# Reworking the tail of the expert loop: last two experts' down products, row statistics and reciprocal roots across PE, DVE and Pool

A Trainium2 kernel in raw Bass, reviewed for correctness before it was run.

## The reference

~~~python
import numpy as np
import jax
import jax.numpy as jnp
def _softmax(x, axis=-1):
    return jax.nn.softmax(x, axis=axis)
def _gelu(x):
    return jax.nn.gelu(x, approximate=True)
def _silu(x):
    return jax.nn.silu(x)
def _sigmoid(x):
    return jax.nn.sigmoid(x)
def _layernorm(x, axis=-1, eps=1e-05):
    m = jnp.mean(x, axis=axis, keepdims=True)
    v = jnp.var(x, axis=axis, keepdims=True)
    return (x - m) / jnp.sqrt(v + eps)
def _scatter_add(tgt, idx, src, axis=0):
    return tgt.at[idx].add(src)
def _segment_sum(src, seg, n):
    return jax.ops.segment_sum(src, seg, n)
kernel_name = 'mk_seq_postln_d1_jaxref_r4_702da6'
def setup_inputs(seed: int=0):
    np.random.seed(seed)
    _w = jnp.asarray
    def _L0_attn_setup():
        import jax, jax.numpy as jnp
        import numpy as np
        B, T, D = (4, 512, 256)
        def ste_sign(x):
            return jax.lax.stop_gradient(jnp.sign(x) - x) + x
        key = jax.random.key(seed)
        kx, kq, kk, kv = jax.random.split(key, 4)
        return {'x': jax.random.normal(kx, (B, T, D), dtype=jnp.float32), 'bv_q': jax.random.normal(kq, (D,), dtype=jnp.float32) * 0.02, 'bv_k': jax.random.normal(kk, (D,), dtype=jnp.float32) * 0.02, 'bv_v': jax.random.normal(kv, (D,), dtype=jnp.float32) * 0.02}
    _L0_attn_in = _L0_attn_setup()
    def _L0_ffn_setup():
        import math
        import jax, jax.numpy as jnp
        import numpy as np
        CAPACITY_FACTOR = 1.25
        key = jax.random.key(seed)
        ks = jax.random.split(key, 5)
        B, S, H, F, E = (4, 1024, 256, 256, 32)
        scale_in = 1.0 / math.sqrt(H)
        scale_mid = 1.0 / math.sqrt(F)
        return {'x': jax.random.normal(ks[0], (B, S, H), dtype=jnp.float32), 'w_router': jax.random.normal(ks[1], (H, E), dtype=jnp.float32) * scale_in, 'w_gate': jax.random.normal(ks[2], (E, H, F), dtype=jnp.float32) * scale_in, 'w_up': jax.random.normal(ks[3], (E, H, F), dtype=jnp.float32) * scale_in, 'w_down': jax.random.normal(ks[4], (E, F, H), dtype=jnp.float32) * scale_mid}
    _L0_ffn_in = _L0_ffn_setup()
    _d = {'L0_attn_x': _L0_attn_in['x'], 'L0_attn_bv_q': _L0_attn_in['bv_q'], 'L0_attn_bv_k': _L0_attn_in['bv_k'], 'L0_attn_bv_v': _L0_attn_in['bv_v'], 'L0_ffn_w_router': _L0_ffn_in['w_router'], 'L0_ffn_w_gate': _L0_ffn_in['w_gate'], 'L0_ffn_w_up': _L0_ffn_in['w_up'], 'L0_ffn_w_down': _L0_ffn_in['w_down']}
    _x0 = _d['L0_attn_x']
    _d['L0_attn_x'] = jax.random.normal(jax.random.fold_in(jax.random.key(seed), 1), (4, 2048, 256), dtype=_x0.dtype)
    del _x0
    return _d
def reference(L0_attn_x, L0_attn_bv_q, L0_attn_bv_k, L0_attn_bv_v, L0_ffn_w_router, L0_ffn_w_gate, L0_ffn_w_up, L0_ffn_w_down):
    def _L0_attn_ref(x, bv_q, bv_k, bv_v):
        import jax, jax.numpy as jnp
        import numpy as np
        B, T, D = (4, 512, 256)
        def ste_sign(x):
            return jax.lax.stop_gradient(jnp.sign(x) - x) + x
        d = x.shape[-1]
        scale = d ** (-0.5)
        bq = ste_sign(bv_q)
        bk = ste_sign(bv_k)
        bv = ste_sign(bv_v)
        Q = ste_sign(x * bq)
        K = ste_sign(x * bk)
        V = x * bv
        scores = jnp.einsum('btd,bsd->bts', Q, K) * scale
        t = x.shape[1]
        causal = jnp.tril(jnp.ones((t, t), dtype=bool))
        scores = jnp.where(causal, scores, -jnp.inf)
        attn = jax.nn.sigmoid(scores * 4.0)
        attn = jnp.where(causal, attn, 0.0)
        return jnp.einsum('bts,bsd->btd', attn, V)
    def _L0_ffn_ref(x, w_router, w_gate, w_up, w_down):
        import math
        import jax, jax.numpy as jnp
        import numpy as np
        CAPACITY_FACTOR = 1.25
        B, S, H = x.shape
        E = w_gate.shape[0]
        T = B * S
        C = int(math.ceil(CAPACITY_FACTOR * T / E))
        xt = x.reshape(T, H)
        logits = xt @ w_router
        probs = jax.nn.softmax(logits, axis=-1)
        top1 = jnp.argmax(probs, axis=-1)
        gate = jnp.take_along_axis(probs, top1[:, None], axis=1)[:, 0]
        onehot = jax.nn.one_hot(top1, E, dtype=jnp.int32)
        pos = jnp.cumsum(onehot, axis=0)[jnp.arange(T), top1] - 1
        accepted = pos < C
        slot = jnp.where(accepted, top1 * C + pos, E * C)
        buf = jnp.zeros((E * C + 1, H), dtype=x.dtype).at[slot].set(xt)
        buf = buf[:E * C].reshape(E, C, H)
        g = jnp.einsum('ech,ehf->ecf', buf, w_gate)
        u = jnp.einsum('ech,ehf->ecf', buf, w_up)
        y = jnp.einsum('ecf,efh->ech', jax.nn.silu(g) * u, w_down)
        out_tok = y.reshape(E * C, H)[jnp.clip(slot, 0, E * C - 1)]
        out_tok = jnp.where(accepted[:, None], out_tok * gate[:, None], 0.0)
        return (xt + out_tok).reshape(B, S, H)
    x = L0_attn_x
    x = _layernorm(x + _L0_attn_ref(x, L0_attn_bv_q, L0_attn_bv_k, L0_attn_bv_v), axis=-1)
    x = _layernorm(x + _L0_ffn_ref(x, L0_ffn_w_router, L0_ffn_w_gate, L0_ffn_w_up, L0_ffn_w_down), axis=-1)
    return x
_drawn_inputs = setup_inputs
def setup_inputs(seed=0):
    import zlib
    import numpy as np
    out = dict(_drawn_inputs(seed))
    spreads = {}
    factors = {}
    for name, (base, spread) in spreads.items():
        noise = np.random.default_rng([zlib.crc32(name.encode()), seed]).standard_normal(out[name].shape)
        drawn = base * np.exp(spread * noise) if base else spread * noise
        out[name] = jnp.asarray(drawn.astype(out[name].dtype))
    for name, factor in factors.items():
        out[name] = (out[name] * factor).astype(out[name].dtype)
    return out
~~~

## The kernel before

This version passed the check below.

Parts that the change does not touch are left out, as marked.

~~~python
from contextlib import ExitStack
import numpy as np
import concourse.bass as bass
from concourse import mybir
ALU = mybir.AluOpType
ACT = mybir.ActivationFunctionType
AX_X = mybir.AxisListType.X
F32 = mybir.dt.float32
F32R = mybir.dt.float32r
BF16 = mybir.dt.bfloat16
U32 = mybir.dt.uint32
P = 128
EPS = 1e-5
MASKED = -30000.0
SKIP = 65536.0
NOBODY = 1 << 20
GT = 4
GQ = GT * P
WRING = 5
SB = 4
PV = SB
SUM = {0: (4, 4), 1: (13, 13), 2: (23, 24), 3: (40, 41)}
ROWS = {0: 5, 1: 13, 2: 24, 3: 41}
STATS = {3: 1, 0: 6, 1: 17, 2: 25}
NORM = {3: (6, 6, 7, 7), 0: (10, 11, 11, 11), 1: (21, 22, 23, 23), 2: (30, 31, 31, 32)}
TURN = {3: 5, 0: 11, 1: 20, 2: 29}
COPY = {3: 9, 0: 14, 1: 23, 2: 33}
ROUTE = {3: 6, 0: 12, 1: 24, 2: 30}
LCOPY = {3: 9, 0: 16, 1: 28, 2: 34}
LTURN = {3: 6, 0: 13, 1: 26, 2: 31}
PICK = {3: 9, 0: 16, 1: 29, 2: 33}
COUNT = {3: 8, 0: 17, 1: 28, 2: 34}
EXPS = {3: 14, 0: 18, 1: 31, 2: 35}
PLACE = {3: 11, 0: 20, 1: 30, 2: 38}
GATE = {3: (14, 15), 0: (18, 19), 1: (30, 30), 2: (37, 39)}
AHEAD = (0, 1)
SIGN = {2: 0, 3: 17, 0: 25, 1: 37}
PREP = {2: 6, 3: 17, 0: 35, 1: 36}
QUERY = {2: 7, 3: 20, 0: 26, 1: 39}
KEY = {1: (1, 3), 2: (8, 10), 3: (26, 27), 0: (31, 33)}
VHIGH = {2: 13, 3: 26, 0: 34, 1: 39}
def kernel_body(nc, x, bv_q, bv_k, bv_v, w_router, w_gate, w_up, w_down, out):
    B, T, D = x.shape
    E, _, F = w_gate.shape
    NT = B * T // P
    NG = T // GQ
    DC, FC = D // P, F // P
    N_TOK = B * T
    CAP = -(-5 * N_TOK // (4 * E))
    ROW = D + 2
    CT = -(-CAP // P)
    CFULL = CAP // P
    CREST = CAP - CFULL * P
    SLOTS = E * CAP
    ZR = 2
    assert NG == 4 and DC == 2 and FC == 2 and NT == 64 and CREST > 0 and E == 32
    STEPS = [(g, j) for g in range(NG) for j in range(GT * g + GT)]
    OFF = [0, 4, 12, 24]
    NS = len(STEPS)
    END = [OFF[g] + GT * g + GT for g in range(NG)]
    U = 4
    assert (E - 4) % U == 0
    out_rows = out.rearrange("b t d -> (b t) d")
    buf = nc.dram_tensor("expert_rows", [SLOTS, ROW], F32)
    buf_rows = buf.ap()
    with ExitStack() as ctx:
        def sb(name, shape, dt):
            return ctx.enter_context(nc.sbuf_tensor(name, shape, dt))
        def sem(name):
            return ctx.enter_context(nc.semaphore(name))
        ps = ctx.enter_context(nc.psum_tensor("ps", [P, 8, 512], F32))
# ... lines 72 to 113 left out
        UR = 2 * U
        raw = xall[:, 0:6 * UR, :].rearrange("p (s k) f -> p s k f", k=6)
        WK = 5
        w_h, w_l = (v_hl[:, n, 0:WK * 3, :].rearrange("p (s k) f -> p s k f", s=3) for n in range(2))
        r_flat = hl_ring[:, :, :, :].rearrange("p a r t -> p (a r t)")
        XN = DC * 2 * CAP
        x_h, x_l = (r_flat[:, n * 2 * XN:(n + 1) * 2 * XN].rearrange("p (s k t) -> p s k t", s=2, t=2 * CAP)
                    for n in range(2))
        HN = FC * CAP
        act_s = a_buf[:, 0:HN].rearrange("p (k t) -> p k t", k=FC)
        act_h = sb("act_h", [P, 2, CAP], F32)
        act_r = sb("act_r", [P, 2, 2, CFULL * P], F32R)
        act_q = sb("act_q", [P, U, CREST], F32)
        xs = sb("xs", [P, U, CT, ROW], F32)
        zero = xs[:, 0, :, :].rearrange("p a w -> p (a w)")[:, 0:ZR * ROW]
        RO = CT * ROW
# ... lines 130 to 135 left out
        zst = sb("zst", [P, CT, 6], F32)
        zmv = sb("zmv", [P, 3, CT, 2], F32)
        zrs = sb("zrs", [P, 3, 4, CT], F32)
        zq = sb("zq", [P, 5, CT], F32)
        NIDS = 2 * U
# ... lines 141 to 197 left out
        slot_ready = sem("slot_ready")
        tok_step = sem("tok_step")
        alone_ready = sem("alone_ready")
        alone_out = [sem(f"alone_out{i}") for i in range(2)]
        scattered = [sem(f"scattered{i}") for i in range(2)]
        raw_in = [sem(f"raw_in{i}") for i in range(UR)]
        xs_in = [sem(f"xs_in{i}") for i in range(U)]
        rest_in = [sem(f"rest_in{i}") for i in range(U)]
        xs_turned = sem("xs_turned")
        xh_ready = sem("xh_ready")
        xl_ready = sem("xl_ready")
        xh_first = sem("xh_first")
        wh_ready = sem("wh_ready")
        wl_ready = sem("wl_ready")
        silu_ready = sem("silu_ready")
        hr_ready = sem("hr_ready")
        hp_ready = sem("hp_ready")
        hh_ready = sem("hh_ready")
        hl_ready = sem("hl_ready")
        h_ready = sem("h_ready")
        gu_done = sem("gu_done")
        y_done = sem("y_done")
        z_step = sem("z_step")
        zst_step = sem("zst_step")
        zmv_clear = sem("zmv_clear")
        zmv_ready = sem("zmv_ready")
        zr_step = sem("zr_step")
        zrs_ready = sem("zrs_ready")
        zq_step = sem("zq_step")
        root_ready = sem("root_ready")
        os_first = sem("os_first")
        ids_in = [sem(f"ids_in{i}") for i in range(NIDS)]
        os_ready = sem("os_ready")
        os_out = [sem(f"os_out{i}") for i in range(3)]
        def atleast(eng, s, value, settle=False):
            if isinstance(value, int) and value <= 0:
                return
            if settle and not isinstance(value, int):
                value = eng.to_reg(value)
                eng.wait_ge(consts, 11)
            eng.wait_ge(s, value)
        block = ctx.enter_context(nc.Block(no_gpsimd_drain=True))
        M0, M1 = 6, 7
        RN = 8
        logits = ps[:, M0, 0:GT * E].rearrange("p (i e) -> p i e", e=E)
        own_pos, over = (ps[:, M0, (GT + n) * E:(GT + n) * E + GT] for n in range(2))
        def x1_by_act(G, tiles):
            return G * GT + (min(tiles, GT // 2) if isinstance(G, int) and G == B * NG - 1 else tiles)
        def tiles_of(e):
            return range(CFULL + e % 2)
        def tiles_to(e):
            return (2 * CFULL + 1) * (e // 2) + CFULL * (e % 2)
        def stored(e):
            return 16 * sum(len(tiles_of(o)) for o in range(e % 3, e + 1, 3))
        def turned_cols(e):
            return (e % 2) * CAP, (e % 2) * CAP + CAP
        def sums(e, t):
            if e == E - 1 and t == 1:
                return ps[:, 0, 0:D]
            return ps[:, 6 + t // 2, (t % 2) * D:(t % 2 + 1) * D]
        def rest_cols(e):
            return (0, CREST) if e % 2 else (CFULL * P, CAP)
        def own_cols(e):
            return (CREST, CAP) if e % 2 else (0, CFULL * P)
        def cols(k):
            g, j = STEPS[k]
            return g, j, max(0, j - GT * g) * P
        @block.sync
        def _(sp):
# ... lines 267 to 294 left out
            for b in range(1, B):
                G = (b - 1) * NG
# ... lines 297 to 320 left out
            def load_xs(e):
                rows = buf_rows[e * CAP:e * CAP + CFULL * P, :]
                sp.dma_start(xs[:, e % U, 0:CFULL, :], rows.rearrange("(i p) w -> p i w", p=P))\
                    .then_inc(xs_in[e % U], 16)
            def load_ids(e):
                o = e % NIDS
                sp.dma_start(ids[:, o, 0:CFULL],
                             buf_rows[e * CAP:e * CAP + CFULL * P, D + 1:D + 2].bitcast(U32)
                             .rearrange("(i p) w -> p (i w)", p=P), allow_slow_non_contiguous=True).then_inc(ids_in[o], 16)
                if e % 2:
                    for h in range(2):
                        rows = buf_rows[(e - 1 + h) * CAP + CFULL * P:(e + h) * CAP, D + 1:D + 2].bitcast(U32)
                        sp.dma_start(ids[h * CREST:(h + 1) * CREST, o, CFULL:CT], rows,
                                     allow_slow_non_contiguous=True).then_inc(ids_in[o], 16)
            def load_rest(m):
                for h in range(2):
                    e = 2 * m + h
                    sp.dma_start(xs[h * CREST:(h + 1) * CREST, m % U, CFULL, :],
                                 buf_rows[e * CAP + CFULL * P:(e + 1) * CAP, :]).then_inc(rest_in[m % U], 16)
            last = (B - 1) * NG
            for e in range(U, UR):
# ... lines 342 to 347 left out
            load_xs(0)
            sp.dma_start(xs[CREST:2 * CREST, 0, CFULL, :], buf_rows[CAP + CFULL * P:2 * CAP, :]).then_inc(rest_in[0], 16)
            load_xs(1)
            store_alone(last + NG - 1, (NG - 1) % 2)
# ... lines 352 to 375 left out
        def _(pool):
# ... lines 377 to 385 left out
            g_.memset(onesb[:, :], 1.0).then_inc(consts, 1)
            g_.memset(mhalf[:, :], -0.5).then_inc(consts, 1)
            g_.memset(mone[:, :], -1.0).then_inc(consts, 1)
            g_.memset(spare[:, :], 0.0).then_inc(consts, 1)
            g_.memset(eps4[:, :], EPS / 4).then_inc(consts, 1)
            pool.wait_ge(consts_step, 4)
            for m in (ident, identb):
# ... lines 393 to 412 left out
            def rstd(G, par):
# ... lines 414 to 417 left out
                var = mv[:, :, 1]
                g_.tensor_scalar(small[:, 0, :], var, EPS, None, ALU.add).then_inc(rstd_step, 1)
                g_.tensor_tensor(small[:, 6, :], mv[:, :, 0], mone[:, :], ALU.mult).then_inc(rstd_step, 1)
                atleast(pool, rstd_step, base + 2, settle=True)
                g_.tensor_tensor(small[:, 1, :], small[:, 0, :], mhalf[:, :], ALU.pow).then_inc(rstd_step, 1)
                atleast(pool, rstd_step, base + 3, settle=True)
                g_.tensor_tensor(small[:, 7, :], small[:, 6, :], small[:, 1, :], ALU.mult).then_inc(rstd_step, 1)
# ... lines 425 to 427 left out
                atleast(pool, rstd_step, base + 6, settle=True)
                g_.tensor_scalar(small[:, 4, :], small[:, 3, :], EPS / 4, None, ALU.add).then_inc(rstd_step, 1)
                atleast(pool, rstd_step, base + 7, settle=True)
                g_.tensor_tensor(small[:, 5, :], small[:, 4, :], mhalf[:, :], ALU.pow).then_inc(rstd_step, 1)
            def rows_alone(G, half, par):
                atleast(pool, rstd_step, G * RN + RN, settle=True)
# ... lines 434 to 438 left out
            def token_numbers(G, par):
                g_.tensor_copy(xrow[:, par, :, D + 1].bitcast(U32), tok[:, :]).then_inc(tok_step, 1)
                atleast(pool, tok_step, G * 2 + 1, settle=True)
                g_.tensor_scalar(tok[:, :], tok[:, :], float(GQ), None, ALU.add).then_inc(tok_step, 1)
                atleast(pool, tok_step, G * 2 + 2, settle=True)
            def scatter(G, par):
# ... lines 445 to 501 left out
            last = (B - 1) * NG
            def second_rstd(R, n):
                e, p = R * U + n, n % 2
                ct, q = CFULL + p, e % 3
                pool.wait_ge(zmv_ready, tiles_to(e + 1))
                g_.tensor_scalar(zrs[:, q, 0, 0:ct], zmv[:, q, 0:ct, 1], EPS / 4, None, ALU.add).then_inc(zr_step, 1)
                g_.tensor_tensor(zrs[:, q, 3, 0:ct], zmv[:, q, 0:ct, 0], mone[:, 0:ct], ALU.mult).then_inc(zr_step, 1)
                pool.wait_ge(zr_step, 3 * e + 2)
                g_.tensor_tensor(zrs[:, q, 1, 0:ct], zrs[:, q, 0, 0:ct], mhalf[:, 0:ct], ALU.pow)\
                    .then_inc(zr_step, 1)
                pool.wait_ge(zr_step, 3 * e + 3)
                g_.tensor_tensor(zrs[:, q, 2, 0:ct], zrs[:, q, 3, 0:ct], zrs[:, q, 1, 0:ct], ALU.mult)\
                    .then_inc(zrs_ready, 1)
            def store(R, n, tiles):
                e, p = R * U + n, n % 2
                pool.wait_ge(ids_in[e % NIDS], 16 * (1 + 2 * p) * (e // NIDS + 1))
                for t in tiles:
# ... lines 519 to 523 left out
                        pool.wait_ge(os_ready, tiles_to(e) + t)
                    g_.indirect_dma_start(
                        out=out_rows, out_offset=bass.IndirectOffsetOnAxis(ap=ids[:, e % NIDS, t:t + 1], axis=0),
                        in_=o_s[e % 3][:, t, :], in_offset=None, bounds_check=N_TOK - 1,
                        oob_is_err=False).then_inc(os_out[e % 3], 16)
            rstd(last + 3, 1)
            scatter(last + 2, 0)
            pool.wait_ge(x1_ready, x1_by_act(last + 3, GT))
            pool.wait_ge(x1_late, GT // 2)
            token_numbers(last + 3, 1)
            scatter(last + 3, 1)
            rows_alone(last + 3, 2 * B - 1, 1)
            def turn(R, n):
                if n >= 3:
                    store(R, n - 3, range(1))
                if n >= 2:
                    second_rstd(R, n - 2)
                if n >= 3:
                    store(R, n - 3, tiles_of(n - 3)[1:])
            turn(0, 0)
            turn(0, 1)
            turn(0, 2)
            for par in range(2):
                pool.wait_ge(alone_out[par], 16 * B * NG // 2)
            for R in range((E - 4) // U):
                for n in range(3, 3 + U):
                    turn(R, n)
            RL = (E - 4) // U
            turn(RL, 3)
            store(RL, 1, range(1))
            second_rstd(RL, 2)
            store(RL, 1, tiles_of(1)[1:])
            store(RL, 2, tiles_of(2))
            store(RL, 3, tiles_of(3))
            for o in range(E - 3, E):
                pool.wait_ge(os_out[o % 3], stored(o))
        @block.scalar
        def _(act):
            s_ = nc.scalar
            for n, v in enumerate((bv_q, bv_k)):
                act.dma_start(bvec[:, n, :], v.rearrange("(c p) -> p c", p=P),
                              allow_slow_non_contiguous=True).then_inc(bvec_in, 16)
            act.wait_ge(consts, 11)
            s_.activation(spare[:, :], spare[:, :], ACT.Sigmoid).then_inc(table_ready, 1)
            def signs(b, q):
                act.wait_ge(x_in[q], (b + 1) * 16)
                if b > 0:
                    atleast(act, qt_in, 16 * ((b - 1) * NG + q))
                atleast(act, sgn_turned, min(b * NG + q, NG))
                s_.activation(sgn[:, :, :, :].rearrange("p c i d -> p i c d"),
                              xall[:, bass.ds(b * (T // P) + GT * q, GT), :].rearrange("p i (c d) -> p i c d", d=P),
                              ACT.Sign)\
                    .then_inc(sgn_ready, 1)
            def values_high(b, q):
                act.wait_ge(vs_ready, b * NG + q + 1)
                atleast(act, pv_done, (b - 1) * NS + OFF[3] + GT * q + GT)
                s_.activation(v_hl[:, 0, GT * q:GT * q + GT, :], v_f32, ACT.Copy).then_inc(vh_ready, 1)
            def weights(b, k):
                g, j, lo = cols(k)
                n = b * NS + k
                act.wait_ge(scores_ready, n + 1)
# ... lines 585 to 615 left out
            def batch(b, first, last):
                for k in range(NS):
# ... lines 618 to 644 left out
                    if last and k in (NS - 4, NS - 2):
                        act.wait_ge(pv_done, (B - 1) * NS + OFF[3] + 2 * WK)
                        high_weights(0, (k - NS + 4) // 2)
            for tiles, landed, done in ((slice(0, GT // 2), x_half, sgn_half), (slice(GT // 2, GT), x_in[0], sgn_ready)):
                act.wait_ge(landed, 16)
                s_.activation(sgn[:, :, tiles, :].rearrange("p c i d -> p i c d"),
# ... lines 651 to 670 left out
            for par in range(2):
                act.wait_ge(scattered[par], 16 * GT * B * NG // 2)
            act.dma_start(xs[0:CREST, 0, CFULL, :], buf_rows[CFULL * P:CAP, :]).then_inc(rest_in[0], 16)
            def high_x(R, n):
                e, p = R * U + n, n % 2
# ... lines 676 to 690 left out
            def high_hidden(R, n):
# ... lines 692 to 694 left out
                atleast(act, y_done, tiles_to(e - 1) if e > 1 else 0)
                s_.activation(act_q[:, e % U, :], ps[:, 3, slice(*rest_cols(e))], ACT.Copy).then_inc(hr_ready, 1)
                s_.activation(act_r[:, p, 0, :], ps[:, 3, lo:hi], ACT.Copy).then_inc(hh_ready, 1)
            def second_norm(R, n):
                e, p = R * U + n, n % 2
                act.wait_ge(zrs_ready, e + 1)
                q = e % 3
                if e >= 3:
                    act.wait_ge(os_out[q], stored(e - 3))
                for t in tiles_of(e)[e == E - 1:]:
                    s_.activation(o_s[q][:, t, :], z[:, q, t, :], ACT.Identity,
                                  bias=zrs[:, q, 2, t:t + 1], scale=zrs[:, q, 1, t:t + 1]).then_inc(os_ready, 1)
            def turn(R, n, ahead=True):
                if ahead and n >= 1:
                    high_weights(R, n + 1)
# ... lines 710 to 725 left out
            RL = (E - 4) // U
# ... lines 727 to 731 left out
            act.wait_ge(zmv_ready, tiles_to(E))
            s_.activation(zq[:, 1, :], zmv[:, (E - 1) % 3, :, 1], ACT.Sqrt, bias=eps4[:, 0:1]).then_inc(root_ready, 1)
            second_norm(RL, 3)
        @block.tensor
        def _(pe):
# ... lines 737 to 814 left out
            def counts(G):
# ... lines 816 to 823 left out
                mm(logits, onesb[:, :], rows[:, GT, :].unsqueeze(1).broadcast_to([P, GT, E]), start=False, stop=True,
                   skip_group_check=True).then_inc(counts_done, 1)
            def batch(b, first, last):
                for k in range(NS):
# ... lines 828 to 840 left out
                    for g in (3, 0, 1, 2):
                        if g == 3 and first:
                            continue
                        G = (b - 1 if g == 3 else b) * NG + g
# ... lines 845 to 878 left out
            G = B * NG - 1
# ... lines 880 to 896 left out
            def turn_x(R, n):
# ... lines 898 to 902 left out
                for c in range(DC):
                    for t in range(CFULL):
                        last = nc.tensor.transpose(ps[:, c, t * P:(t + 1) * P], xs[:, e % U, t, c * P:(c + 1) * P],
                                                   ident[:, :])
                if e % 2 == 0:
                    pe.wait_ge(rest_in[m % U], 32 * (m // U + 1))
                    for c in range(DC):
                        last = nc.tensor.transpose(ps[:, c, CFULL * P:CT * P], xs[:, m % U, CFULL, c * P:(c + 1) * P],
                                                   ident[:, :])
                last.then_inc(xs_turned, 1)
            def gate_up(R, n, f):
                e, p = R * U + n, n % 2
                if f == 0:
                    pe.wait_ge(wl_ready, e + 1)
                    pe.wait_ge(xh_ready, e + 1)
                    if e == 0:
                        pe.wait_ge(xh_first, 1)
                lo, hi = turned_cols(e)
                xh, xl = (x[:, e // 2 % 2, :, lo:hi] for x in (x_h, x_l))
                for u in range(2):
                    if u == 0:
                        atleast(pe, silu_ready, FC * (e - 1) + f + 1 if e > 0 else 0)
                    else:
                        atleast(pe, hl_ready if f == 0 else h_ready, e)
                    o = ps[:, 2 + 2 * f + u, 0:CAP]
                    for c in range(DC):
                        wh = w_h[:, e % 3, 2 * u + c, f * P:(f + 1) * P]
                        wl = w_l[:, e % 3, 2 * u + c, f * P:(f + 1) * P]
                        mm(o, wh, xh[:, c, :], start=(c == 0), stop=False)
                        mm(o, wl, xh[:, c, :], start=False, stop=False)
                if f == 0:
                    pe.wait_ge(xl_ready, e + 1)
                for u in range(2):
                    o = ps[:, 2 + 2 * f + u, 0:CAP]
                    for c in range(DC):
                        wh = w_h[:, e % 3, 2 * u + c, f * P:(f + 1) * P]
                        last = mm(o, wh, xl[:, c, :], start=False, stop=(c == DC - 1))
                last.then_inc(gu_done, 1)
            def down(R, n):
                e, s, p = R * U + n, (R * U + n) % UR, n % 2
                pe.wait_ge(hl_ready, e + 1)
                pe.wait_ge(h_ready, e + 1)
                pe.wait_ge(raw_in[s], 48 * (e // UR + 1))
                atleast(pe, z_step, tiles_to(e))
                wh, wl = w_h[:, e % 3, 4, :], w_l[:, e % 3, 4, :]
                lo, hi = own_cols(e)
                for t in range(CFULL):
                    o = sums(e, t)
                    at, ah = slice(t * P, t * P + P), slice(lo + t * P, lo + t * P + P)
                    mm(o, act_r[:, p, 0, at], wh, start=(t == 0 or e == E - 1), stop=False, skip_group_check=True)
                    mm(o, act_r[:, p, 0, at], wl, start=False, stop=False, skip_group_check=True)
                    mm(o, act_r[:, p, 1, at], wh, start=False, stop=False, skip_group_check=True)
                    last = mm(o, act_h[:, p, ah], raw[:, s, 5, :], start=False, stop=True, skip_group_check=True)
                    last.then_inc(y_done, 1)
                if p == 1:
                    pe.wait_ge(hr_ready, e + 1)
                    for f in range(FC):
                        for m in (e - 1, e):
                            rows = slice((m % 2) * CREST, (m % 2) * CREST + CREST)
                            h = act_q[:, m % U, :] if f == 0 else act_h[:, m % 2, slice(*rest_cols(m))]
                            last = mm(ps[rows, 7, 0:D], h, raw[:, m % UR, 4 + f, :], start=(f == 0), stop=(f == FC - 1),
                                      skip_group_check=True)
                    last.then_inc(y_done, 1)
            def turn(R, n, ahead=True):
                gate_up(R, n, 0)
                if ahead:
                    turn_x(R, n + 1)
                if n >= 1:
                    down(R, n - 1)
                gate_up(R, n, 1)
            pe.wait_ge(below_ready, B * NG)
            pe.wait_ge(slot_ready, B * NG)
            pe.wait_ge(zmv_clear, 1)
            turn_x(0, 0)
            keep_warm(2, bank=M0)
            turn(0, 0)
            turn(0, 1)
            for R in range((E - 4) // U):
                for n in range(2, 2 + U):
                    turn(R, n)
            RL = (E - 4) // U
            turn(RL, 2)
            turn(RL, 3, ahead=False)
            down(RL, 3)
        @block.vector
        def _(dve):
            v_ = nc.vector
            dve.wait_ge(bvec_in, 32)
            v_.tensor_scalar(bneg[:, :, :], bvec[:, :, :], 0.0, None, ALU.is_lt).then_inc(bias_step, 1)
            dve.wait_ge(bias_step, 1)
            v_.scalar_tensor_tensor(out=bsgn[:, :, :], in0=bvec[:, :, :], scalar=0.0, in1=bneg[:, :, :],
# ... lines 994 to 997 left out
            dve.wait_ge(bv_row_in, 16)
            v_.tensor_scalar(bv_neg[:, :], bv_row[:, :], 0.0, None, ALU.is_lt).then_inc(bias_step, 1)
            dve.wait_ge(bias_step, 2)
            v_.scalar_tensor_tensor(out=bv_row[:, :], in0=bv_row[:, :], scalar=0.0, in1=bv_neg[:, :],
# ... lines 1002 to 1009 left out
            def keys(b, q, c):
                if b == 0:
                    dve.wait_ge(qt_ready, q + 1)
                else:
                    dve.wait_ge(qt_in, 16 * ((b - 1) * NG + q + 1))
                v_.tensor_scalar(k_t[:, c, q * GQ:(q + 1) * GQ], q_t[:, q, c, :], qk_sgn[:, c:c + 1], None, ALU.mult)\
                    .then_inc(kt_ready, 1)
            def low(b, k):
# ... lines 1018 to 1025 left out
            def residual(G, i, done, par):
                dve.wait_ge(pv_done, done)
                atleast(dve, x1_ready, (G - 1) * GT)
                v_.tensor_tensor(res[par][:, i:i + 2, :], ps[:, PV + i // 2, :].rearrange("p (i d) -> p i d", d=D),
                                 xall[:, bass.ds(G * GT + i, 2), :], ALU.add).then_inc(res_ready, 2)
            def row_statistics(G, i, par):
                dve.wait_ge(res_ready, G * GT + i + 2)
# ... lines 1033 to 1040 left out
            SN = 7
# ... lines 1042 to 1062 left out
            def place(G, par):
# ... lines 1064 to 1066 left out
                with nc.allow_low_precision("whole numbers up to 64 are exact"):
                    v_.tensor_reduce(hot[:, 1 - G % 2, GT, :], hot[:, G % 2, :, :].rearrange("p i e -> p e i"), AX_X,
                                     ALU.add).then_inc(seen_ready, 1)
                dve.wait_ge(pos_read, G + 1)
                v_.tensor_reduce(own_pos, pm[:, :, :], AX_X, ALU.add).then_inc(route_step, 1)
                dve.wait_ge(route_step, base + 1)
                v_.tensor_scalar(over, own_pos, CAP + 0.5, SKIP, ALU.is_gt, ALU.mult).then_inc(route_step, 1)
                v_.scalar_tensor_tensor(out=rt[:, 0, :], in0=topd[:, :], scalar=-float(CAP), in1=own_pos,
                                        op0=ALU.mult, op1=ALU.add).then_inc(route_step, 1)
                dve.wait_ge(route_step, base + 3)
                v_.scalar_tensor_tensor(out=slot[:, par, :], in0=rt[:, 0, :], scalar=E * CAP - 1.0, in1=over,
                                        op0=ALU.add, op1=ALU.add).then_inc(slot_ready, 1)
            def gate(G, par, part):
                if part == 0:
# ... lines 1081 to 1086 left out
                dve.wait_ge(gate_step, 3 * G + 2)
                v_.tensor_reduce(rt[:, 1, :], quot[:, :, :], AX_X, ALU.add).then_inc(gate_step, 1)
                dve.wait_ge(gate_step, 3 * G + 3)
                v_.reciprocal(xrow[:, par, :, D], rt[:, 1, :]).then_inc(gate_ready, 1)
            def place_and_gate(G, par):
# ... lines 1092 to 1094 left out
                dve.wait_ge(exp_ready, 1)
                v_.tensor_reduce(rt[:, 1, :], quot[:, :, :], AX_X, ALU.add).then_inc(gate_step, 1)
                dve.wait_ge(pos_read, G + 1)
                v_.tensor_reduce(own_pos, pm[:, :, :], AX_X, ALU.add).then_inc(route_step, 1)
                dve.wait_ge(gate_step, 3 * G + 1)
                v_.tensor_scalar(rt[:, 1, :], rt[:, 1, :], 2.0, None, ALU.mult).then_inc(gate_step, 1)
                dve.wait_ge(route_step, base + 1)
                v_.tensor_scalar(over, own_pos, CAP + 0.5, SKIP, ALU.is_gt, ALU.mult).then_inc(route_step, 1)
                v_.scalar_tensor_tensor(out=rt[:, 0, :], in0=topd[:, :], scalar=-float(CAP), in1=own_pos,
                                        op0=ALU.mult, op1=ALU.add).then_inc(route_step, 1)
                dve.wait_ge(gate_step, 3 * G + 2)
                v_.reciprocal(xrow[:, par, :, D], rt[:, 1, :]).then_inc(gate_ready, 1)
                dve.wait_ge(route_step, base + 3)
                v_.scalar_tensor_tensor(out=slot[:, par, :], in0=rt[:, 0, :], scalar=E * CAP - 1.0, in1=over,
                                        op0=ALU.add, op1=ALU.add).then_inc(slot_ready, 1)
            def low_weights(R, n):
                e, s, p = R * U + n, (R * U + n) % UR, n % 2
# ... lines 1112 to 1116 left out
            def batch(b, first, last):
                for k in range(NS):
# ... lines 1119 to 1137 left out
                    for g in (3, 0, 1, 2):
                        if g == 3 and first:
                            continue
                        G = (b - 1 if g == 3 else b) * NG + g
# ... lines 1142 to 1159 left out
            v_.tensor_copy(q_t[:, 0, 1, :], turned).then_inc(qt_ready, 1)
            v_.tensor_scalar(k_t[:, 1, 0:GQ], turned, qk_sgn[:, 1:2], None, ALU.mult).then_inc(key_first, 1)
            dve.wait_ge(vs_first, 1)
            v_.tensor_copy(v_hl[:, 0, 0:1, :], v_f32[:, 0:1, :]).then_inc(vh_first, 1)
# ... lines 1164 to 1170 left out
            G = B * NG - 1
# ... lines 1172 to 1187 left out
            place_and_gate(G, 1)
            v_.memset(zmv[:, :, :, :], 0.0).then_inc(zmv_clear, 1)
            dve.wait_ge(zmv_clear, 1)
            dve.wait_ge(scattered[1], 16 * GT * B * NG // 2)
            low_weights(0, 0)
            low_weights(0, 1)
            def low_x(R, n):
                e, p = R * U + n, n % 2
                dve.wait_ge(xh_ready, e + 1)
                atleast(dve, gu_done, FC * (e - 2))
                w = CFULL * P + P if p == 0 else CFULL * P
                lo = 0 if p == 0 else 2 * CAP - w
                v_.tensor_tensor(x_l[:, e // 2 % 2, :, lo:lo + w], ps[:, 0:DC, 0:w],
                                 x_h[:, e // 2 % 2, :, lo:lo + w].bitcast(F32), ALU.subtract).then_inc(xl_ready, 1)
            def hidden(R, n, f):
# ... lines 1203 to 1207 left out
                else:
                    atleast(dve, y_done, tiles_to(e if p == 0 else e - 1))
                    v_.tensor_tensor(act_h[:, p, :], act_s[:, f, :], up, ALU.mult).then_inc(h_ready, 1)
            def low_hidden(R, n):
                e, p = R * U + n, n % 2
                lo, hi = own_cols(e)
                dve.wait_ge(hh_ready, e + 1)
                v_.tensor_tensor(act_r[:, p, 1, :], ps[:, 3, lo:hi], act_r[:, p, 0, :].bitcast(F32),
                                 ALU.subtract).then_inc(hl_ready, 1)
            def z_statistics(e, t):
                dve.wait_ge(z_step, tiles_to(e) + t + 1)
                v_.bn_stats(zst[:, t, :], z[:, e % 3, t, :]).then_inc(zst_step, 1)
            def combine(R, n, between=None):
                e, p = R * U + n, n % 2
                m, q = e // 2, e % 3
                atleast(dve, os_ready, tiles_to(e - 2) if e >= 3 else 0)
                dve.wait_ge(xs_in[e % U], 16 * (e // U + 1))
                if p == 1:
                    dve.wait_ge(rest_in[m % U], 32 * (m // U + 1))
                for t in tiles_of(e):
                    rows = xs[:, m % U if t == CFULL else e % U, t, :]
                    dve.wait_ge(y_done, tiles_to(e) + (t + 1 if t == CFULL or e == E - 1 else CFULL))
                    v_.scalar_tensor_tensor(out=z[:, q, t, :], in0=sums(e, t),
                                            scalar=rows[:, D:D + 1], in1=rows[:, 0:D],
                                            op0=ALU.mult, op1=ALU.add).then_inc(z_step, 1)
                    if e == E - 1:
                        z_statistics(e, t)
                    elif t > 0 and between is None:
                        z_statistics(e, t - 1)
                if between is not None:
                    between()
                    z_statistics(e, 0)
                if e < E - 1:
                    z_statistics(e, tiles_of(e)[-1])
                atleast(dve, zrs_ready, e - 2)
                for t in tiles_of(e):
                    dve.wait_ge(zst_step, tiles_to(e) + t + 1)
                    v_.bn_aggr(zmv[:, q, t, :], zst[:, t, :]).then_inc(zmv_ready, 1)
            def turn(R, n, ahead=True):
                hidden(R, n, 0)
                if ahead and n >= 1:
                    low_weights(R, n + 1)
                if ahead:
                    low_x(R, n + 1)
                low_hidden(R, n)
                if n % 2 == 1:
                    combine(R, n - 1, between=lambda: hidden(R, n, 1))
                    return
                if n >= 1:
                    combine(R, n - 1)
                hidden(R, n, 1)
            dve.wait_ge(xs_turned, 1)
            v_.tensor_copy(x_h[:, 0, 1, 0:CT * P], ps[:, 1, 0:CT * P]).then_inc(xh_first, 1)
            dve.wait_ge(xh_first, 1)
            low_x(0, 0)
            turn(0, 0)
            turn(0, 1)
            for R in range((E - 4) // U):
                for n in range(2, 2 + U):
                    turn(R, n)
            RL = (E - 4) // U
            turn(RL, 2)
            turn(RL, 3, ahead=False)
            combine(RL, 3)
            dve.wait_ge(zmv_ready, tiles_to(E))
            v_.tensor_scalar(zq[:, 0, :], zmv[:, (E - 1) % 3, :, 1], EPS / 4, None, ALU.add).then_inc(zq_step, 1)
            dve.wait_ge(root_ready, 1)
            v_.reciprocal(zq[:, 2, :], zq[:, 1, :]).then_inc(zq_step, 1)
            dve.wait_ge(zq_step, 2)
            v_.tensor_tensor(zq[:, 3, :], zq[:, 2, :], zq[:, 0, :], ALU.mult).then_inc(zq_step, 1)
            dve.wait_ge(zq_step, 3)
            v_.scalar_tensor_tensor(out=zq[:, 4, :], in0=zq[:, 3, :], scalar=-0.5, in1=zq[:, 2, :],
                                    op0=ALU.mult, op1=ALU.mult).then_inc(zq_step, 1)
            dve.wait_ge(zq_step, 4)
            v_.scalar_tensor_tensor(out=zrs[:, (E - 1) % 3, 1, :], in0=zq[:, 4, :], scalar=1.5, in1=zq[:, 2, :],
                                    op0=ALU.add, op1=ALU.mult).then_inc(zq_step, 1)
            dve.wait_ge(zq_step, 5)
            dve.wait_ge(os_out[(E - 1) % 3], stored(E - 4))
            v_.tensor_scalar(o_s[(E - 1) % 3][:, 0, :], z[:, (E - 1) % 3, 0, :], zmv[:, (E - 1) % 3, 0, 0:1],
                             zrs[:, (E - 1) % 3, 1, 0:1], ALU.subtract, ALU.mult).then_inc(os_first, 1)
            v_.scalar_tensor_tensor(out=zrs[:, (E - 1) % 3, 2, :], in0=zmv[:, (E - 1) % 3, :, 0], scalar=-1.0,
                                    in1=zrs[:, (E - 1) % 3, 1, :],
                                    op0=ALU.mult, op1=ALU.mult).then_inc(zrs_ready, 1)
_INS = ["L0_attn_x", "L0_attn_bv_q", "L0_attn_bv_k", "L0_attn_bv_v", "L0_ffn_w_router", "L0_ffn_w_gate",
        "L0_ffn_w_up", "L0_ffn_w_down"]
_OUTS = [((4, 2048, 256), "float32")]
def kernel(**inputs):
    import numpy as _np
    import concourse.bacc as _bacc
    from concourse import mybir as _mybir
    from concourse.bass_utils import run_bass_kernel_spmd as _run
    nc = _bacc.Bacc("TRN2", target_bir_lowering=False, num_devices=1)
    arrays, args = {}, []
    for name in _INS:
        a = _np.ascontiguousarray(inputs[name])
        arrays[f"in_{name}_dram"] = a
        args.append(nc.dram_tensor(f"in_{name}_dram", a.shape, _mybir.dt.from_np(a.dtype), kind="ExternalInput").ap())
    for i, (shape, dtype) in enumerate(_OUTS):
        dt = _mybir.dt.from_np(_np.dtype(dtype))
        args.append(nc.dram_tensor(f"out_{i}_dram", shape, dt, kind="ExternalOutput").ap())
# ... lines 1308 to 1312 left out
~~~

## The change

The change shortens the end of the kernel, where the last experts' work is no longer hidden. For the last expert, PE starts the three products of the first hidden half of both tiles before the second half is ready, and waits for `h_ready` only before the remaining products. DVE finishes all of expert 30's combine before the last `hidden`. DVE also takes over the epsilon add and the bias product of expert 30's normalisation, so Pool keeps only the power, handed over through `zeps_ready` and `zpow_ready`.

~~~diff
--- before.py
+++ after.py
@@ -224,8 +224,10 @@
         zr_step = sem("zr_step")
         zrs_ready = sem("zrs_ready")
         zq_step = sem("zq_step")
         root_ready = sem("root_ready")
+        zeps_ready = sem("zeps_ready")
+        zpow_ready = sem("zpow_ready")
         os_first = sem("os_first")
         ids_in = [sem(f"ids_in{i}") for i in range(NIDS)]
         os_ready = sem("os_ready")
         os_out = [sem(f"os_out{i}") for i in range(3)]
@@ -550,9 +552,11 @@
                     turn(R, n)
             RL = (E - 4) // U
             turn(RL, 3)
             store(RL, 1, range(1))
-            second_rstd(RL, 2)
+            pool.wait_ge(zeps_ready, 1)
+            g_.tensor_tensor(zrs[:, (E - 2) % 3, 1, 0:CFULL], zrs[:, (E - 2) % 3, 0, 0:CFULL], mhalf[:, 0:CFULL], ALU.pow)\
+                .then_inc(zpow_ready, 1)
             store(RL, 1, tiles_of(1)[1:])
             store(RL, 2, tiles_of(2))
             store(RL, 3, tiles_of(3))
             for o in range(E - 3, E):
@@ -940,19 +944,28 @@
                 last.then_inc(gu_done, 1)
             def down(R, n):
                 e, s, p = R * U + n, (R * U + n) % UR, n % 2
                 pe.wait_ge(hl_ready, e + 1)
-                pe.wait_ge(h_ready, e + 1)
+                if e < E - 1:
+                    pe.wait_ge(h_ready, e + 1)
                 pe.wait_ge(raw_in[s], 48 * (e // UR + 1))
                 atleast(pe, z_step, tiles_to(e))
                 wh, wl = w_h[:, e % 3, 4, :], w_l[:, e % 3, 4, :]
                 lo, hi = own_cols(e)
+                if e == E - 1:
+                    for t in range(CFULL):
+                        at = slice(t * P, t * P + P)
+                        mm(sums(e, t), act_r[:, p, 0, at], wh, start=True, stop=False, skip_group_check=True)
+                        mm(sums(e, t), act_r[:, p, 0, at], wl, start=False, stop=False, skip_group_check=True)
+                        mm(sums(e, t), act_r[:, p, 1, at], wh, start=False, stop=False, skip_group_check=True)
+                    pe.wait_ge(h_ready, e + 1)
                 for t in range(CFULL):
                     o = sums(e, t)
                     at, ah = slice(t * P, t * P + P), slice(lo + t * P, lo + t * P + P)
-                    mm(o, act_r[:, p, 0, at], wh, start=(t == 0 or e == E - 1), stop=False, skip_group_check=True)
-                    mm(o, act_r[:, p, 0, at], wl, start=False, stop=False, skip_group_check=True)
-                    mm(o, act_r[:, p, 1, at], wh, start=False, stop=False, skip_group_check=True)
+                    if e < E - 1:
+                        mm(o, act_r[:, p, 0, at], wh, start=(t == 0), stop=False, skip_group_check=True)
+                        mm(o, act_r[:, p, 0, at], wl, start=False, stop=False, skip_group_check=True)
+                        mm(o, act_r[:, p, 1, at], wh, start=False, stop=False, skip_group_check=True)
                     last = mm(o, act_h[:, p, ah], raw[:, s, 5, :], start=False, stop=True, skip_group_check=True)
                     last.then_inc(y_done, 1)
                 if p == 1:
                     pe.wait_ge(hr_ready, e + 1)
@@ -1249,9 +1262,9 @@
                     low_weights(R, n + 1)
                 if ahead:
                     low_x(R, n + 1)
                 low_hidden(R, n)
-                if n % 2 == 1:
+                if n % 2 == 1 and ahead:
                     combine(R, n - 1, between=lambda: hidden(R, n, 1))
                     return
                 if n >= 1:
                     combine(R, n - 1)
@@ -1267,8 +1280,14 @@
                     turn(R, n)
             RL = (E - 4) // U
             turn(RL, 2)
             turn(RL, 3, ahead=False)
+            v_.tensor_scalar(zrs[:, (E - 2) % 3, 0, 0:CFULL], zmv[:, (E - 2) % 3, 0:CFULL, 1], EPS / 4, None, ALU.add)\
+                .then_inc(zeps_ready, 1)
+            dve.wait_ge(zpow_ready, 1)
+            v_.scalar_tensor_tensor(out=zrs[:, (E - 2) % 3, 2, 0:CFULL], in0=zmv[:, (E - 2) % 3, 0:CFULL, 0], scalar=-1.0,
+                                    in1=zrs[:, (E - 2) % 3, 1, 0:CFULL], op0=ALU.mult, op1=ALU.mult)\
+                .then_inc(zrs_ready, 1)
             combine(RL, 3)
             dve.wait_ge(zmv_ready, tiles_to(E))
             v_.tensor_scalar(zq[:, 0, :], zmv[:, (E - 1) % 3, :, 1], EPS / 4, None, ALU.add).then_inc(zq_step, 1)
             dve.wait_ge(root_ready, 1)
~~~

## The check

The check is the build for the chip, then a run in the instruction-level simulator with its race detector on. The run must end, and the outputs must be finite and agree with the reference within bounds. The ways it can end:

A. it passes
B. a data race: two accesses to the same memory (SBUF, PSUM or DRAM) that nothing orders, a PSUM bank conflict among them
C. a semaphore race: a wait that different increments can meet, or an increment or clear that is not ordered with a wait and can change what the wait sees
D. deadlock or hang: instructions wait on each other for ever, whether the build finds the cycle, the simulator stops, or the run times out
E. NaN or inf turns up in an output or on the way
F. wrong values: finite, but they differ from the reference by more than the check allows
G. a read of memory that was never written or still holds another tile's data, or an access out of bounds
H. the build refuses the kernel: no space, an operand or instruction that the hardware rules do not allow, or a check of the builder such as low-precision accumulation
I. the chip stops the program with an error

## The review, before the run

Numbers used: CAP = 320, CFULL = 2, CREST = 64, E = 32, RL = 7. `tiles_to(30)` = 75, `tiles_to(31)` = 77, `tiles_to(32)` = 80. Expert 30 uses slot 0 of `zmv` and `zrs`; expert 31 uses slot 1.

**PE, `down(31)`.**
- The early products read `act_r[:, 1, 0]` (ACT) and `act_r[:, 1, 1]` (DVE). `hl_ready >= 32` covers both, since `low_hidden` itself waits for `hh_ready`.
- `sums(31, 0)` is in bank 6. `z_step >= 77` means both expert 30 reads of that bank are finished.
- `sums(31, 1)` is in bank 0, last used by `turn_x(31)`. Its readers are covered by the `xh_ready` and `xl_ready` waits in `gate_up`.
- The two open groups lie in different banks, each with its own `start=True`, so neither clears the other's written-bits.
- The later `act_h` products still follow `h_ready >= 32`. `y_done` increments are unchanged in number and order.

**Reuse of `zrs` slot 0.** Its previous user is expert 27.
- `combine(30)` waits for `zrs_ready >= 28`, so Pool's use for 27 is over.
- It also waits for `os_ready >= tiles_to(28)`, so ACT's reads for 27 are over.
- Pool's power inherits both through `zeps_ready`. Safe.

**Counts.**
- `zrs_ready` gets 30 increments from Pool (experts 0 to 29), then two from DVE.
- DVE's increment for 30 follows `zpow_ready`. Pool reaches that after the store of expert 29's first tile, whose data needs ACT to have met `zrs_ready >= 30`. The increments are ordered.
- ACT sees the power result through DVE's wait on `zpow_ready`.
- Dropping expert 30's `zr_step` increments harms nothing, because no later wait uses them.

**Deadlock.** DVE now blocks on Pool before `combine(31)`. Pool needs expert 29's normalised rows and `zeps_ready`; neither depends on `combine(31)`. `combine(30)` needs `y_done >= 77`, and PE issues `down(30)` before `gate_up(31, 1)`. No cycle is visible.

**Numerics.** Variance plus EPS/4, power -0.5, then minus mean times root: the same formula as `second_rstd`.

**The least trusted place** is the first new DVE instruction: `v_.tensor_scalar(zrs[:, (E - 2) % 3, 0, 0:CFULL], zmv[:, (E - 2) % 3, 0:CFULL, 1], ...)`.
- It reads `zmv[:, 0, 0:2, 1]`, written by the two `v_.bn_aggr(zmv[:, q, t, :], ...)` of `combine(30)` on the same engine. These raise `zmv_ready` to 76 and 77.
- The old reader, Pool's `second_rstd`, began with `pool.wait_ge(zmv_ready, tiles_to(e + 1))`, that is 77. The move to DVE dropped that wait, and no `dve.wait_ge(zmv_ready, tiles_to(E - 1))` replaces it.

Only `hidden(RL, 3, 1)` stands between writer and reader. Its waits cannot supply the order: before the change the same call ran, as `between`, ahead of these `bn_aggr` instructions. Anything it waits for must therefore be reachable without them.

Program order on DVE does not show that the earlier instruction is complete when the later one reads. The Trainium skill's page "VectorE: DVE Perf Modes" says the drain between DVE instructions does not make a same-engine read after write safe, and that a semaphore does. It also reports one intervening instruction as hiding the effect on silicon, so values may well come out right. A detector that looks for ordering would still see none.

The kernel follows that rule elsewhere. The last expert's read of `zmv` has `dve.wait_ge(zmv_ready, tiles_to(E))`. `bn_aggr` waits on `zst_step`. `place_and_gate` waits on `gate_step` and `route_step` even with other DVE instructions in between. The new read is the exception among the DVE code shown.

The repair is `dve.wait_ge(zmv_ready, tiles_to(E - 1))` before the epsilon add.

The main doubt is whether the detector accepts same-engine order after an intervening instruction.

Chances: A 20%, B 71%, C 2%, D 3%, E 0.5%, F 1.5%, G 1%, H 0.5%, I 0.5%.

Forecast: B

## The result

The version failed with a data race.

~~~text
RaceCondition: Single-core race (core 0)
READ(zmv) without proper synchronization with prior op WRITE(zmv) which is DVE instruction #1013, but this READ is only synchronized with DVE instructions through #1012.
Prior Instruction I-11096 : DVE BNStatsAggregate wait:S[zst_step]>=76 out=[dt.float32@zmv_set:[[18, 128], [1, 2]]] in=[dt.float32@zst_set:[[18, 128], [1, 6]]]  update:S[zmv_ready]++1
Current Instruction I-11102 : DVE TensorScalarPtr out=[dt.float32@zrs_set:[[36, 128], [1, 2]]] in=[dt.float32@zmv_set+1:[[18, 128], [2, 2]], 0.0000025] op0=AluOpType.add reverse0=False op1=AluOpType.bypass reverse1=False apply_transpose=False is_tensor_scalar_addr=False is_scalar_tensor_tensor=False is_tensor_tensor_scan=False negate_second_output=False  update:S[zeps_ready]++1
~~~

## The repair

A later version passed the same check. Against the failing version:

~~~diff
--- before.py
+++ after.py
@@ -1275,18 +1275,19 @@
             low_x(0, 0)
             turn(0, 0)
             turn(0, 1)
             for R in range((E - 4) // U):
                 for n in range(2, 2 + U):
                     turn(R, n)
             RL = (E - 4) // U
             turn(RL, 2)
             turn(RL, 3, ahead=False)
+            dve.wait_ge(zmv_ready, tiles_to(E - 1))
             v_.tensor_scalar(zrs[:, (E - 2) % 3, 0, 0:CFULL], zmv[:, (E - 2) % 3, 0:CFULL, 1], EPS / 4, None, ALU.add)\
                 .then_inc(zeps_ready, 1)
             dve.wait_ge(zpow_ready, 1)
             v_.scalar_tensor_tensor(out=zrs[:, (E - 2) % 3, 2, 0:CFULL], in0=zmv[:, (E - 2) % 3, 0:CFULL, 0], scalar=-1.0,
                                     in1=zrs[:, (E - 2) % 3, 1, 0:CFULL], op0=ALU.mult, op1=ALU.mult)\
                 .then_inc(zrs_ready, 1)
             combine(RL, 3)
             dve.wait_ge(zmv_ready, tiles_to(E))
             v_.tensor_scalar(zq[:, 0, :], zmv[:, (E - 1) % 3, :, 1], EPS / 4, None, ALU.add).then_inc(zq_step, 1)
~~~

## Why

**The fault.** Expert 30's epsilon add moved from Pool to DVE without its wait. On Pool, `second_rstd` began with `pool.wait_ge(zmv_ready, tiles_to(e + 1))`, which for e = 30 is `zmv_ready >= 77`. The new DVE instruction reads `zmv[:, (E - 2) % 3, 0:CFULL, 1]` with no wait in front of it. Its producers are two DVE instructions, and nothing but program order on that engine stands between them and the read.

**Order of events on DVE.** `turn(RL, 3, ahead=False)` now calls `combine(RL, 2)`, which is expert 30, and then `hidden(RL, 3, 1)`. In `combine` with `between` left at None and two tiles, DVE issues:

1. two `scalar_tensor_tensor` into `z`;
2. two `bn_stats`, raising `zst_step`;
3. `bn_aggr` of tile 0, after `zst_step >= 75 + 0 + 1 = 76`;
4. `bn_aggr` of tile 1, after `zst_step >= 77`.

After the call comes the multiply of `hidden`, and then the new add.

**The message against this.** The prior instruction carries `wait:S[zst_step]>=76`, so it is the `bn_aggr` of expert 30's tile 0. It writes two values at the start of slot 0, which is `30 % 3`. The current instruction reads `zmv_set+1` with step 2 and count 2, so its first element is the variance just written. The destination, `zrs`, and the constant 0.0000025 (EPS / 4) identify the add.

The writer is DVE #1013, and the reader is ordered only through #1012. By the code order above, the instruction directly before that `bn_aggr` is the `bn_stats` of tile 1. The wait `zst_step >= 77` of the second `bn_aggr` covers exactly that one. Naming #1012 this way is an inference from the code. The last wait in the chain thus ends one instruction short of the first `bn_aggr`, and the waits of `hidden` add nothing that reaches it.

The second `bn_aggr` writes the other variance that the add reads, and has no wait after it either. The report printed names the first pair alone.

**The repair.** It is one line, `dve.wait_ge(zmv_ready, tiles_to(E - 1))`, before the add. `tiles_to(31)` is 77. The `bn_aggr` instructions raise `zmv_ready` by one each, 75 for experts 0 to 29 and two for expert 30, and expert 31's come later in DVE order. The value 77 can therefore be met only when both of expert 30's aggregates are complete.

This orders the real read behind the real writes, so it is a cure and not a way round the checker. It also covers the later read of the means by the new `scalar_tensor_tensor`. It cannot block for ever on its own account, because both increments come from instructions already issued ahead of it.

**What is not involved.** The later version passed with everything else in the change unchanged: the split of `down` for the last expert, the moved `h_ready` wait, the Pool power, `zeps_ready`, `zpow_ready`, and the `and ahead` condition in `turn`. None of these is at fault under this check.

**Not settled.** No comparison of the failing version's output with the reference is shown, so whether its values would have been right is unknown.

## On a chip

Harm on a chip is possible in principle but not shown here. The Trainium skill's page "VectorE: DVE Perf Modes" reports stale same-engine reads on trn2 when no semaphore stands between two consecutive DVE instructions, and also that one intervening DVE instruction removed the effect; here the multiply of `hidden` intervenes. No run of this kernel on a chip is shown, so the values may well have come out right, by spacing and not by a guarantee.

## The review in hindsight

The review forecast the right letter, named the reading instruction and its writers, and gave the very line of the repair. The deciding step was to follow a piece of work from one engine to another and ask where its wait went: `pool.wait_ge(zmv_ready, tiles_to(e + 1))` was in the old code and nothing replaced it.

The argument about `hidden` also held. The same call used to run ahead of these `bn_aggr` instructions, so its waits could not depend on them.

There is one small flaw. "Only `hidden(RL, 3, 1)` stands between writer and reader" is true of the second `bn_aggr`. For the first, the second `bn_aggr` stands between as well, and its `zst_step >= 77` wait is what sets how far the existing order reaches. Working that out would have predicted the reported pair: the first aggregate, one instruction beyond the last one known complete.

## What to carry to other kernels

When work moves from one engine to another, list every wait the old place had and find its counterpart in the new place. Moving the work onto the engine that produces its input does not make the wait redundant: the race detector here did not accept program order on DVE as completion, even with another instruction in between. For each new read, go through the waits ahead of it on that engine and work out the latest producing instruction that they cover. Here the wait `zst_step >= 77`, on the semaphore of the stage before, did not cover the `bn_aggr` instructions issued after that stage.
